# A change to a kernel

A Trainium2 kernel in raw Bass. Each change is traced through the code before it is run; then its result is given, and at the end why.

## The inputs

From the reference program:

~~~python
kernel_name = 'mk_gnn_preln_d4_gnn_r32_fa12d4'
~~~

The reference program's inputs, by name, type and shape:

~~~text
x: float32 [3125, 128]
src: int32 [100000]
dst: int32 [100000]
edge_attr_64: float32 [100000, 64]
edge_type_4: int32 [100000]
edge_weight: float32 [100000]
edge_weight1: float32 [100000, 1]
node_vec1: float32 [3125, 1]
L1_gnn_W: float32 [128, 128]
L1_gnn_att_src: float32 [8, 16]
L1_gnn_att_dst: float32 [8, 16]
L1_gnn_bias: float32 [128]
L2_gnn_W1: float32 [4, 128, 128]
L2_gnn_b1: float32 [128]
L2_gnn_W2: float32 [4, 128, 128]
L2_gnn_b2: float32 [128]
L2_gnn_W3: float32 [4, 128, 128]
L2_gnn_b3: float32 [128]
L3_gnn_Wq: float32 [128, 128]
L3_gnn_bq: float32 [128]
L3_gnn_Wk: float32 [128, 128]
L3_gnn_bk: float32 [128]
L3_gnn_Wv: float32 [128, 128]
L3_gnn_bv: float32 [128]
L3_gnn_We: float32 [64, 8]
L3_gnn_be: float32 [8]
L3_gnn_Wc1: float32 [1, 32]
L3_gnn_bc1: float32 [32]
L3_gnn_Wc2: float32 [32, 8]
L3_gnn_bc2: float32 [8]
L3_gnn_Wd1: float32 [1, 16]
L3_gnn_bd1: float32 [16]
L3_gnn_Wd2: float32 [16, 8]
L3_gnn_bd2: float32 [8]
L3_gnn_Wo: float32 [128, 128]
L3_gnn_bo: float32 [128]
L3_gnn_gamma: float32 [128]
L3_gnn_beta: float32 [128]
~~~

## The kernel

This version passes the check below. Parts that the changes do not touch are left out, as marked.

~~~python
import concourse.bass as bass
from concourse import mybir
from contextlib import ExitStack
F32 = mybir.dt.float32
I32 = mybir.dt.int32
BF16 = mybir.dt.bfloat16
ALU = mybir.AluOpType
ACT = mybir.ActivationFunctionType
AXX = mybir.AxisListType.X
P = 128
N = 3125
D = 128
W = -(-N // P)
NP = W * P
# ... lines 15 to 40 left out
S = sum(CAPS)
# ... lines 42 to 49 left out
class Chain:
    def __init__(self, engine, sem):
        self.engine, self.sem, self.n = engine, sem, 0
    def __call__(self, instruction):
        instruction.then_inc(self.sem, 1)
        self.n += 1
        self.engine.wait_ge(self.sem, self.n)
# ... lines 57 to 82 left out
def in_one_block(k, *stages):
    with k.nc.Block() as block:
        engines = {"sync": block.sync, "gpsimd": block.gpsimd, "vector": block.vector,
                   "scalar": block.scalar, "tensor": block.tensor}
        for name in engines:
            bodies = [stage[name] for stage in stages if name in stage]
            if bodies:
                @engines[name]
                def _(engine):
                    for body in bodies:
                        body(engine)
# ... lines 94 to 99 left out
def norm_steps(k, ctx, tag, src, dst, relu=True, loads=(), late=(), ahead=None, beside=None):
# ... lines 101 to 108 left out
    def vector(v):
# ... lines 110 to 120 left out
        if beside is not None:
            v.wait_ge(s_ld, 16 * len(loads))
            beside(v, step)
# ... lines 124 to 434 left out
def sort_by_dst(k, io, edges, unsorted):
# ... lines 436 to 442 left out
    with ExitStack() as ctx:
# ... lines 444 to 454 left out
        s_own, s_v, s_pos, s_list, s_back, s_kept, s_st, s_fin, s_z, s_w1 = (
            k.sem(f"sort_{name}") for name in ("own_made", "v", "places_made", "listed", "read_back", "kept",
                                               "stored", "reloaded", "dist_cleared", "dist_loaded"))
# ... lines 458 to 462 left out
        def if_unsorted(body):
            def run(engine):
                needed = engine.value_load(unsorted[0:1, 0:1], min_val=0, max_val=E)
                with engine.If(needed):
                    body(engine)
                with engine.Else():
                    engine.nop()
                engine.nop(nofuse=True)
# ... lines 471 to 540 left out
                         "gpsimd": if_unsorted(gpsimd), "sync": if_unsorted(sync)})
def attr_terms(k, io, ctx, unsorted, space):
    A = 64
    PAIRS = 4
    CHUNKS = 7
    GROUPS = EC // (2 * PAIRS * CHUNKS)
    per = 2 * PAIRS * CHUNKS
    chunks = GROUPS * CHUNKS
    attr = space[:, 0:2 * per * A].rearrange("p (q e a) -> p q e a", q=2, a=A)
    attr_t = k.sb(ctx, "attr_t", [P, 2, PAIRS, P])
    we2 = k.sb(ctx, "we_twice", [P, 2, HEADS])
    be = k.sb(ctx, "be_row", [1, per, HEADS])
    kept = k.sb(ctx, "attr_kept", [P, 2, per, HEADS])
    s_z, s_w = k.sem("attr_cleared"), k.sem("attr_weights_loaded")
    s_at = [k.sem(f"attr_loaded{q}") for q in range(2)]
    s_tr, s_cp, s_mm, s_ev = (k.sem(f"attr_{name}") for name in ("transposed", "copied", "terms_done", "terms_kept"))
    s_st = [k.sem(f"attr_terms_stored{q}") for q in range(2)]
    rest = E - (P - 1) * EC
    linear = k.nc.dram_tensor("attr_terms_by_edge", [P * EC, HEADS], F32).ap()
    view = linear.rearrange("(p e) r -> p e r", e=EC)
    turn_in = space[:, 0:TILE_COLS * HEADS].rearrange("p (c e h) -> p c e h", e=P, h=HEADS)
    turn_out = k.sb(ctx, "attr_turned", [P, 2, HEADS, P])
    whole, more = EC // P * P, EC - EC // P * P
    C7 = TILE_COLS // P
    s_back, s_turn, s_tkept = (k.sem(f"attr_{name}") for name in ("terms_read", "terms_turned", "turns_kept"))
    s_tst = [k.sem(f"attr_turns_stored{q}") for q in range(2)]
    def gpsimd(pool):
        pool.memset(we2[:, :, :], 0.0).then_inc(s_z, 1)
        pool.wait_ge(s_z, 1)
        pool.memset(attr[96:P, :, :, :], 0.0).then_inc(s_z, 1)
        pool.wait_ge(s_z, 2)
    def transposes(pe, c):
        g, n = divmod(c, CHUNKS)
        if n == 0:
            parts = sum(3 if h * per < rest else 2 for h in range(g % 2, g + 1, 2))
            pe.wait_ge(s_at[g % 2], 16 * parts)
        if c >= 2:
            pe.wait_ge(s_cp, c - 1)
        for a in range(PAIRS):
            e = n * 2 * PAIRS + 2 * a
            ins = pe.transpose(k.ps[c % 2][:, a * P:(a + 1) * P],
                               attr[:, g % 2, e:e + 2, :].rearrange("p a b -> p (a b)"), k.ident[:, :])
        ins.then_inc(s_tr, 1)
    def products(pe, c):
        g, n = divmod(c, CHUNKS)
        if n == 0:
            if g >= 2:
                pe.wait_ge(s_ev, g - 1)
            pe.matmul(k.ps[2 + g % 2][:, 0:per * HEADS], k.ones[0:1, :], be[:, :, :].rearrange("p e h -> p (e h)"),
                      start=True, stop=False)
        pe.wait_ge(s_cp, c + 1)
        for a in range(PAIRS):
            col = (n * PAIRS + a) * 2 * HEADS
            ins = pe.matmul(k.ps[2 + g % 2][:, col:col + 2 * HEADS], attr_t[:, c % 2, a, :],
                            we2[:, :, :].rearrange("p a b -> p (a b)"), start=False,
                            stop=n == CHUNKS - 1 and a == PAIRS - 1)
        ins.then_inc(s_mm, 1)
    def tensor(pe, first, last):
        if first == 0:
            pe.wait_ge(s_w, 48)
            transposes(pe, 0)
        for c in range(first, last):
            if c + 1 < chunks:
                transposes(pe, c + 1)
            products(pe, c)
    def scalar(act):
        for c in range(chunks):
            g, n = divmod(c, CHUNKS)
            act.wait_ge(s_tr, c + 1)
            if c >= 2:
                act.wait_ge(s_mm, c - 1)
            act.copy(attr_t[:, c % 2, :, :], k.ps[c % 2][:, :].rearrange("p (a b) -> p a b", b=P)).then_inc(s_cp, 1)
# ... lines 613 to 619 stand in the diff
            rows = P if c < EC // P else more
            for j in range(2):
                n = c * 2 + j
                if n >= 2:
                    pe.wait_ge(s_tkept, n - 1)
                for h in range(4):
                    ins = pe.transpose(k.ps[n % 2][:, h * P:h * P + rows], turn_in[0:rows, c, :, j * 4 + h],
                                       k.ident[0:rows, 0:rows])
                ins.then_inc(s_turn, 1)
    def keep_turns(act):
        for c in range(C7):
            rows = P if c < EC // P else more
            if c >= 2:
                act.wait_ge(s_tst[c % 2], 16 * (c // 2))
            for j in range(2):
                n = c * 2 + j
# ... lines 636 to 652 stand in the diff
            act.wait_ge(s_st[g % 2], 16 * (g // 2))
        act.copy(kept[:, g % 2, :, :], k.ps[2 + g % 2][:, 0:per * HEADS].rearrange("p (e h) -> p e h", h=HEADS))\
            .then_inc(s_ev, 1)
    def load(sp, table, g):
        q, e = g % 2, g * per
        if g >= 2:
            sp.wait_ge(s_tr, (g - 1) * CHUNKS)
        whole = table[0:(P - 1) * EC, :].rearrange("(p e) a -> p e a", e=EC)
        sp.dma_start(attr[0:112, q, :, :], whole[0:112, e:e + per, :]).then_inc(s_at[q], 16)
        sp.dma_start(attr[112:P - 1, q, :, :], whole[112:P - 1, e:e + per, :]).then_inc(s_at[q], 16)
        n = min(per, rest - e)
        if n > 0:
            at = (P - 1) * EC + e
            sp.dma_start(attr[P - 1:P, q, 0:n, :], table[at:at + n, :].rearrange("(p e) a -> p e a", p=1))\
                .then_inc(s_at[q], 16)
    def store(sp, g):
        sp.wait_ge(s_ev, g + 1)
        sp.dma_start(view[:, g * per:(g + 1) * per, :], kept[:, g % 2, :, :]).then_inc(s_st[g % 2], 16)
    def sync(sp):
        sp.wait_ge(s_z, 2)
        sp.dma_start(we2[0:A, 0, :], io["L3_gnn_We"]).then_inc(s_w, 16)
        sp.dma_start(we2[A:2 * A, 1, :], io["L3_gnn_We"]).then_inc(s_w, 16)
        with k.nc.allow_non_contiguous_dma(reason="one short row, once"):
            sp.dma_start(be[:, :, :], io["L3_gnn_be"].rearrange("(a b h) -> a b h", a=1, b=1)
                         .to_broadcast([1, per, HEADS])).then_inc(s_w, 16)
        needed = sp.value_load(unsorted[0:1, 0:1], min_val=0, max_val=E)
        def both(table):
            for g in range(GROUPS):
                load(sp, table, g)
                if g >= 2:
                    store(sp, g - 2)
            for g in range(GROUPS - 2, GROUPS):
                store(sp, g)
        with sp.If(needed):
            both(k.sorted_attr)
        with sp.Else():
            both(io["edge_attr_64"])
# ... lines 690 to 697 stand in the diff
PER_WINDOW = P // J
AJ = W * J
BATCH = 8
HALVES = 2
TURN = BATCH * HALVES
VISITS = -(-(TE + BLOCKS + W * (TURN - 1)) // P) * P
TO_KEY = 32
class BlockCounts:
    CHUNKS = [(n, min(PSUM_BANK, VISITS - n)) for n in range(0, VISITS, PSUM_BANK)]
    PREP, DEG_WINDOWS, DEG_PARTS = (4, 5, 6, 7), 3, 5
    def __init__(self, k, const, rows):
        self.k, self.rows = k, rows
        f16 = mybir.dt.float16
        C7 = TILE_COLS // P
        self.at_aj = k.sb(const, "block_iota", [P, W, J], f16)
        self.visit_no = k.sb(const, "visit_iota", [P, VISITS], f16)
        self.tile_at = k.sb(const, "tile_numbers", [P, C7])
        self.vals = k.sb(const, "tile_values", [P, 4, TILE_COLS], BF16)
        self.up = k.sb(const, "tiles_up", [P, 2, P], BF16)
        self.down = k.sb(const, "degrees_down", [P, 2, P])
        self.one16 = k.sb(const, "one_row", [1, P], BF16)
        self.last_f = k.sb(const, "tile_last", [P, C7])
        self.near_d = k.sb(const, "degree_iota", [P, self.DEG_PARTS * P], f16)
        self.level = k.sb(const, "level_starts", [P, 3])
        self.deg_level = k.sb(const, "degree_levels", [P, W])
        self.key = k.sb(const, "visit_key", [P, VISITS])
        self.low_src = k.sb(const, "visit_low_src", [P, VISITS], BF16)
        self.table = k.sb(const, "visit_banks", [1, VISITS // BATCH], I32)
        self.group_i = k.sb(const, "window_groups", [1, W + 1], I32)
        self.iota16 = k.sb(const, "count_iota", [P, P], BF16)
        self.zero = k.sb(const, "count_zero", [1, PSUM_BANK], BF16)
        self.full = k.sb(const, "full_tiles", [P, 2, 3])
        self.pick = k.sb(const, "first_tile_pick", [P, W + 1])
        with ExitStack() as prep:
            self.junk = k.sb(prep, "count_junk", [P, PSUM_BANK])
            self.win = k.sb(prep, "window_visits", [P, 4, W])
            self.win_i = k.sb(prep, "window_visits_i", [P, W], I32)
            self.col = k.sb(prep, "block_columns", [P, 2, 3])
            self.sel = k.sb(prep, "block_select", [P, W])
            self.first_of = k.sb(prep, "block_first_of_window", [P, 2])
            self.jump = k.sb(prep, "block_jumps", [P, 2, P], BF16)
            self.minus = k.sb(prep, "block_minus", [P, 2, P], BF16)
            self.place = k.sb(prep, "block_bank", [P, 2, P], BF16)
            self.past = k.sb(prep, "block_past", [P, 2, VISITS], BF16)
            self.tile = k.sb(prep, "visit_tile", [P, VISITS], f16)
            self.sel_tile = k.sb(prep, "visit_select", [P, C7, VISITS], BF16)
            self.vals_i = k.sb(prep, "tile_values_i", [P, TILE_COLS], I32)
            self.bank_f = k.sb(prep, "visit_bank", [1, VISITS])
            self.packed = k.sb(prep, "visit_packed_banks", [1, VISITS // BATCH])
        with ExitStack() as late:
            self.step_h = k.sb(late, "tile_steps_high", [P, C7, P], BF16)
            self.step_l = k.sb(late, "tile_steps_low", [P, C7, P + 1], BF16)
            self.last_b = k.sb(late, "tile_last_batch", [P, 2, C7])
            self.over = k.sb(late, "tiles_behind", [P, 2, C7, self.DEG_PARTS * P], BF16)
            self.inside = k.sb(late, "degree_inside", [P, W])
            self.upto = k.sb(late, "edges_up_to", [P, W])
            self.deg_junk = k.sb(late, "degree_junk", [P, PSUM_BANK])
        ring = ExitStack()
        self.hot_aj = k.sb(ring, "hot_block", [P, HALVES, BATCH, AJ], BF16)
        self.hot_s = k.sb(ring, "hot_low_src", [P, HALVES, BATCH, P], BF16)
        self.crow = k.sb(ring, "count_rows", [P, 2, W, P])
        ring.close()
        (self.s_io, self.s_cv, self.s_full, self.s_fsum, self.s_off, self.s_bank, self.s_sel, self.s_out, self.s_taken,
         self.s_up, self.s_steps, self.s_over, self.s_deg, self.s_in, self.s_upto, self.s_shift, self.s_hot, self.s_used,
         self.s_sum, self.s_row, self.s_z, self.s_dv) = (
            k.sem(f"count_{name}") for name in
            ("iotas", "v", "full_counted", "full_spread", "jumps_made", "past_made", "visits_selected", "prepared",
             "prepared_taken", "tiles_up", "steps_made", "behind_made", "degrees_summed", "degrees_inside", "upto_made",
             "degrees_shifted", "hot", "used", "window_summed", "row_copied", "zero_set", "degree_steps"))
        self.s_st = [k.sem(f"count_stored{q}") for q in range(2)]
        self.outs = [(what, c) for what in ("off", "key", "src", "bank") for c in range(len(self.CHUNKS))]
    def gpsimd(self, pool):
        C7 = TILE_COLS // P
# ... lines 771 to 787 left out
        C7 = TILE_COLS // P
# ... lines 789 to 868 left out
            v.tensor_copy(self.bank_f[:, cols], ps[0:1, :]).then_inc(self.s_taken, 1)
        v.wait_ge(self.s_taken, 4 * n)
        place = self.bank_f[0:1, :].rearrange("p (n g) -> p n g", g=BATCH)
        step(v.tensor_copy(self.packed[:, :], place[:, :, BATCH - 1]))
        for g in range(BATCH - 2, -1, -1):
            step(v.scalar_tensor_tensor(self.packed[:, :], self.packed[:, :], float(PER_WINDOW), place[:, :, g], ALU.mult,
                                        ALU.add))
        step(v.tensor_copy(self.table[:, :], self.packed[:, :]))
        v.nop(nofuse=True).then_inc(self.s_z, 1)
    def degrees(self, v):
        step = Chain(v, self.s_dv)
        self.stored(v)
        k, C7 = self.k, TILE_COLS // P
        half = TILE_COLS // 2
        step(v.memset(self.step_l[:, :, P:P + 1], 1.0))
        for n, to in ((0, self.step_h[:, :, :]), (1, self.step_l[:, :, 0:P])):
            for h in range(2):
                v.wait_ge(self.s_steps, n * 2 + h + 1)
                cols = slice(h * half, (h + 1) * half)
                step(v.tensor_tensor(self.deg_junk[:, 0:half], k.ps[4 + n * 2 + h][:, 0:half], self.vals[:, n, cols],
                                     ALU.subtract))
                for c in range(C7):
                    a, b = max(c * P, h * half), min((c + 1) * P, (h + 1) * half)
                    if a < b:
                        step(v.tensor_copy(to[:, c, a - c * P:b - c * P], self.deg_junk[:, a - h * half:b - h * half]))
        v.nop(nofuse=True).then_inc(self.s_upto, 1)
        def behind(n):
            if n >= 2:
                v.wait_ge(self.s_deg, (n - 1) * self.DEG_PARTS)
            step(v.tensor_scalar(self.last_b[:, n % 2, :], self.last_f[:, :], float(-n * self.DEG_PARTS * P), None, ALU.add))
            for c in range(C7):
                ins = v.tensor_scalar(self.over[:, n % 2, c, :], self.near_d[:, :], self.last_b[:, n % 2, c:c + 1], None,
                                      ALU.is_ge)
            ins.then_inc(self.s_over, 1)
        def inside(n):
            for w in range(n * self.DEG_PARTS, (n + 1) * self.DEG_PARTS):
                at = self.k.ps[self.PREP[w % 4]]
                v.wait_ge(self.s_deg, w + 1)
                v.tensor_scalar(self.deg_junk[:, w % 4 * P:(w % 4 + 1) * P], at[:, 0:P], self.deg_level[:, w:w + 1], None,
                                ALU.is_le, ALU.add, accum_out=self.inside[:, w:w + 1]).then_inc(self.s_in, 1)
                v.tensor_copy(self.upto[:, w:w + 1], at[:, P:P + 1]).then_inc(self.s_in, 1)
        parts = W // self.DEG_PARTS
        behind(0)
        for n in range(parts):
            if n + 1 < parts:
                behind(n + 1)
            inside(n)
        v.wait_ge(self.s_in, 2 * W)
        step(v.scalar_tensor_tensor(self.upto[:, :], self.upto[:, :], float(P), self.inside[:, :], ALU.mult, ALU.add))
        v.nop(nofuse=True).then_inc(self.s_upto, 1)
        v.wait_ge(self.s_shift, 1)
        step(v.tensor_tensor(k.deg[:, :], self.upto[:, :], k.ps[4][:, 0:W], ALU.subtract))
        v.nop(nofuse=True).then_inc(self.s_deg, 1)
    def first_tiles(self, pe):
        pe.wait_ge(self.s_full, 1)
        pe.matmul(self.k.ps[7][:, 0:W + 1], self.k.ones[:, :], self.pick[:, :], start=True, stop=True)\
            .then_inc(self.s_fsum, 1)
    def prepare_sums(self, pe):
        C7, n = TILE_COLS // P, len(self.CHUNKS)
        pe.wait_ge(self.s_bank, 1)
        for i, (what, c) in enumerate(self.outs):
            ps, cols = self.number(i)
            if i >= len(self.PREP):
                pe.wait_ge(self.s_taken, i - len(self.PREP) + 1)
            if i == n:
                pe.wait_ge(self.s_sel, 1)
            left = {"off": self.jump, "key": self.minus, "bank": self.place}.get(what)
            blocks = [(left[:, h, :], self.past[:, h, cols]) for h in range(2)] if left is not None else []
            values = [(self.vals[:, f, t * P:(t + 1) * P], self.sel_tile[:, t, cols])
                      for f in {"key": (0, 1, 2), "src": (3,)}.get(what, ()) for t in range(C7)]
            parts = blocks + values
# ... lines 940 to 946 stand in the diff
        pe.wait_ge(self.s_row, (W + 1) * PER_WINDOW)
        for n in range(2):
            for h in range(2):
                to = k.ps[4 + n * 2 + h]
                a, b = h * half, (h + 1) * half
                pe.matmul(to[:, 0:half], self.up[:, 0, :], self.vals[:, n, a:b], start=True, stop=False)
# ... lines 953 to 958 stand in the diff
            if at == 0:
                pe.wait_ge(self.s_over, part + 1)
            if w >= 4:
                pe.wait_ge(self.s_in, 2 * (w - 3))
            to = k.ps[self.PREP[w % 4]]
            cols = slice(at * P, (at + 1) * P)
            for c in range(C7):
                pe.matmul(to[:, 0:P + 1], self.over[:, part % 2, c, cols], self.step_l[:, c, :], start=c == 0, stop=False)
                pe.matmul(to[:, 0:P], self.over[:, part % 2, c, cols], self.step_h[:, c, :], start=False, stop=False)
            for n in range(2):
                ins = pe.matmul(to[:, 0:P], self.one16[:, :], self.vals[0:1, n, 0:P], start=False, stop=n == 1)
            ins.then_inc(self.s_deg, 1)
        pe.wait_ge(self.s_upto, 2)
        pe.matmul(k.ps[4][:, 0:W], self.down[:, 0, :], self.upto[:, :], start=True, stop=False)
        pe.matmul(k.ps[4][:, 1:W], self.down[:, 1, :], self.upto[:, 0:W - 1], start=False, stop=True)\
            .then_inc(self.s_shift, 1)
    def one_hots(self, v):
        every = v.value_load(self.group_i[0:1, W:W + 1], min_val=1, max_val=VISITS // TURN)
        with v.Fori(0, every) as m:
            for h in range(HALVES):
                v.wait_ge(self.s_used, m * HALVES + (h + 1))
                v.nop(nofuse=True)
                for n in range(BATCH):
                    v.tensor_scalar(self.hot_aj[:, h, n, :], self.at_aj[:, :, :].rearrange("p a j -> p (a j)"),
                                    self.key[:, bass.ds(m * TURN + (h * BATCH + n), 1)], None, ALU.is_equal)
                v.tensor_tensor(self.hot_s[:, h, :, :],
                                bc(self.low_src[:, bass.ds(m * TURN + h * BATCH, BATCH)].unsqueeze(2), [P, BATCH, P]),
                                bc(self.iota16[:, :].unsqueeze(1), [P, BATCH, P]), ALU.is_equal).then_inc(self.s_hot, 1)
    def sums(self, pe):
        k = self.k
        pe.wait_ge(self.s_z, 1)
        pe.sem_inc(self.s_used, HALVES)
        pe.sem_inc(self.s_row, PER_WINDOW)
        with pe.Fori(0, W) as w:
            first = pe.value_load(self.group_i[0:1, bass.ds(w, 1)], min_val=0, max_val=VISITS // TURN - 1)
            behind = pe.value_load(self.group_i[0:1, bass.ds(w + 1, 1)], min_val=1, max_val=VISITS // TURN)
            for b in range(PER_WINDOW):
                pe.wait_ge(self.s_row, w * PER_WINDOW + b + 1)
                pe.nop(nofuse=True)
                pe.matmul(k.ps[b][:, 0:AJ], self.zero[:, 0:P], self.zero[:, 0:AJ], start=True, stop=False)
            with pe.Fori(first, behind) as m:
                for h in range(HALVES):
                    banks = pe.value_load(self.table[0:1, bass.ds(m * HALVES + h, 1)], min_val=0,
                                          max_val=PER_WINDOW ** BATCH - 1)
                    pe.wait_ge(self.s_hot, m * HALVES + (h + 1))
                    pe.nop(nofuse=True)
                    for n in range(BATCH):
                        bank = banks // PER_WINDOW ** n
                        if n + 1 < BATCH:
                            bank = bank % PER_WINDOW
                        ins = pe.matmul(k.psum[:, bass.ds(bank * PSUM_BANK, AJ)], self.hot_s[:, h, n, :],
                                        self.hot_aj[:, h, n, :], start=False, stop=False)
                    ins.then_inc(self.s_used, 1)
            for b in range(PER_WINDOW):
                pe.matmul(k.ps[b][:, 0:AJ], self.zero[:, 0:P], self.zero[:, 0:AJ], start=False, stop=True)\
                    .then_inc(self.s_sum, 1)
    def over_windows(self, engine, body):
        with engine.Fori(0, W // 2) as i:
            for q in range(2):
                body(i * 2 + q, q, i)
        body(W - 1, 0, W // 2)
    def keep_rows(self, act):
        def keep(w, q, i):
            act.wait_ge(self.s_st[q], i * 16 + 16)
            for b in range(PER_WINDOW):
                act.wait_ge(self.s_sum, w * PER_WINDOW + b + 1)
                act.nop(nofuse=True)
                act.copy(self.crow[:, q, :, b * J:(b + 1) * J],
                         self.k.ps[b][:, 0:AJ].rearrange("p (a j) -> p a j", j=J)).then_inc(self.s_row, 1)
        self.over_windows(act, keep)
    def store_rows(self, sp):
        for s in self.s_st:
            sp.sem_inc(s, 16)
        def store(w, q, i):
            sp.wait_ge(self.s_row, (w + 2) * PER_WINDOW)
            sp.nop(nofuse=True)
# ... lines 1035 to 1041 stand in the diff
@own_semaphores
def sort_count_filter(k, io, first, inner, edges, h, tiles, rec, pos, unsorted):
    node, wgt, rows, rows1 = edges
    C7 = TILE_COLS // P
    per = PSUM_BANK // P
    space = k.sb(inner, "attr_space", [P, 2 * 56 * 64])
    attr = attr_terms(k, io, inner, unsorted, space)
    last = k.sb(inner, "last_row_pick", [P, P])
    idle = k.sb(inner, "src_idle", [P, EC])
    ranking = ExitStack()
    s_io, s_cv, s_pos, s_rows, s_turn, s_tile, s_last = (
        k.sem(name) for name in ("idle_made", "src_v", "src_places_made", "tile_rows_cast", "tiles_turned", "tiles_kept",
                                 "last_row_spread"))
    s_sent = k.pool_dma_sems("src_sent")
    counts = BlockCounts(k, inner, rows)
    key = k.sb(ranking, "src_key", [P, EC])
    typ = k.sb(ranking, "src_type", [P, EC])
    tmp = k.sb(ranking, "src_tmp", [P, EC], I32)
    rowsf = k.sb(ranking, "tile_rows_f", [P, 2, C7, P])
    light_key = k.sb(ranking, "light_key", [P, EC])
    pairs = pair_places(k, ranking, key[:, :], node[:, 1, :], tmp[:, :], typ[:, :], light_key[:, :],
                        rowsf[:, :, :, :].rearrange("p f c e -> p (f c e)"), (s_turn, 2))
    ranks = places(k, "sort_src", ranking, light_key[:, :], W, pos[:, :], idle[:, :], True, start=k.start_src, bank=6,
                   ready=s_pos, first=pairs["ranks"], spread=pairs["spread"], all_keys=key[:, :], where=tmp)
    ranking.close()
    inner.close()
    filter_sums = filter_stages(k, io, first, h, tiles, tiles[:, 2, 0:EC], counts)
    def gpsimd(pool):
        attr["gpsimd"](pool)
        pool.iota(idle[:, :], [[1, EC]], base=TT * P, channel_multiplier=0,
                  allow_small_or_imprecise_dtypes=True).then_inc(s_io, 1)
        counts.gpsimd(pool)
        pool.wait_ge(k.s_list_pads, 16 * CH)
        pool.wait_ge(s_pos, 1)
        send_edges(pool, s_sent, rec, pos, k.list_src)
    def vector(v):
        for f in range(2):
            v.tensor_copy(rowsf[:, f, :, :], rows[:, f, :, :]).then_inc(s_rows, 1)
        v.tensor_scalar(last[:, :], k.pid[:, 0:1].to_broadcast([P, P]), float(P - 1), None, ALU.is_equal)\
            .then_inc(s_rows, 1)
        step = Chain(v, s_cv)
        step(v.tensor_copy(typ[:, :], node[:, 2, :]))
        step(v.tensor_copy(rec[:, :, 3], node[:, 1, :]))
        step(v.scalar_tensor_tensor(rec[:, :, 0], rec[:, :, 3], float(TYPES), typ[:, :], ALU.mult, ALU.add))
        step(v.tensor_copy(rec[:, :, 1], node[:, 0, :]))
        step(v.tensor_copy(rec[:, :, 2], wgt))
        high_part(v, step, key[:, :], tmp[:, :], node[:, 0, :])
        v.wait_ge(s_io, 1)
        ranks["vector"](v)
        v.wait_ge(s_last, 1)
        counts.prepare(v)
        counts.one_hots(v)
    def scalar(act):
        for f in range(3):
            for h, n in ((0, PSUM_BANK), (1, TILE_COLS - PSUM_BANK)):
                act.wait_ge(s_turn, f + 1)
# ... lines 1098 to 1103 stand in the diff
                pe.wait_ge(s_rows, f + 1)
            for c in range(C7):
                ins = pe.transpose(k.ps[2 * f + c // per][:, c % per * P:(c % per + 1) * P],
                                   rowsf[:, f, c, :] if f < 2 else rows1[:, c, :], k.ident[:, :])
            ins.then_inc(s_turn, 1)
        pe.wait_ge(s_rows, 3)
        pe.wait_ge(s_tile, 6)
        for h, n in ((0, PSUM_BANK), (1, TILE_COLS - PSUM_BANK)):
            ins = pe.matmul(k.ps[4 + h][:, 0:n], last[:, :], tiles[:, 1, h * PSUM_BANK:h * PSUM_BANK + n],
                            start=True, stop=True)
        ins.then_inc(s_last, 1)
        attr["tensor"](pe, 0, 16)
        pairs["tensor"](pe)
        attr["tensor"](pe, 16, 60)
        ranks["tensor"](pe)
# ... lines 1119 to 1131 stand in the diff
    H1 = 16
    wd1 = k.sb(ctx, "wd1_all", [P, H1])
    bd1 = k.sb(ctx, "bd1_all", [P, H1])
    wd2 = k.sb(ctx, "wd2_all", [P, H1 * HEADS])
    bd2 = k.sb(ctx, "bd2_all", [P, HEADS])
    hid = k.sb(ctx, "dist_hidden", [P, 2, EC])
    dterm = k.sb(ctx, "dist_term", [P, HEADS, EC])
    s_w, s_hid, s_ac, s_st = (k.sem("dist_weights_loaded"), k.sem("dist_hidden_made"), k.sem("dist_steps"),
                              k.sem("dist_stored"))
    flat = lambda name: io[name].rearrange("a b -> (a b)").partition_broadcast(P)
    vec = lambda name: io[name].partition_broadcast(P)
    loads = [(wd1, flat("L3_gnn_Wd1")), (bd1, vec("L3_gnn_bd1")), (wd2, flat("L3_gnn_Wd2")), (bd2, vec("L3_gnn_bd2"))]
    def hidden(act, units):
        for j in units:
            if j == 0:
                act.wait_ge(s_w, 16 * len(loads))
            if j >= 2:
                act.wait_ge(s_ac, HEADS * (j - 1))
            act.activation(hid[:, j % 2, :], dist, ACT.Relu, bias=bd1[:, j:j + 1], scale=wd1[:, j:j + 1]).then_inc(s_hid, 1)
    def vector(v):
        for j in range(H1):
            v.wait_ge(s_hid, j + 1)
            for h in range(HEADS):
                weight = wd2[:, j * HEADS + h:j * HEADS + h + 1]
                if j == 0:
                    ins = v.tensor_scalar(dterm[:, h, :], hid[:, 0, :], weight, bd2[:, h:h + 1], ALU.mult, ALU.add)
                else:
                    v.wait_ge(s_ac, (j - 1) * HEADS + h + 1)
                    ins = v.scalar_tensor_tensor(dterm[:, h, :], hid[:, j % 2, :], weight, dterm[:, h, :],
                                                 ALU.mult, ALU.add)
                ins.then_inc(s_ac, 1)
    def load(sp):
        for to, what in loads:
            sp.dma_start(to[:, :], what).then_inc(s_w, 16)
    def store(sp):
        sp.wait_ge(s_ac, HEADS * H1)
        sp.dma_start(k.dist_terms, dterm[:, :, :]).then_inc(s_st, 16)
    def stored(sp):
        sp.wait_ge(s_st, 16)
    return {"load": load, "vector": vector, "scalar": hidden, "store": store, "stored": stored, "units": H1,
            "room": dterm[:, :, :].rearrange("p h e -> p (h e)"), "left": (s_st, 16)}
def by_step(ap):
    return ap.rearrange("p (c g) -> p g c", c=CH)
def in_loop_order(ap):
    return ap.rearrange("p (g c) -> p g c", c=CH)
def visits(k, ctx, tiles):
    win = k.sb(ctx, "visit_window", [P, T])
    win_src = k.win_src
    node = k.sb(ctx, "visit_nodes", [P, 2, T])
    past = k.sb(ctx, "visit_past", [P, 2, T])
    from_b = k.sb(ctx, "visit_starts", [P, W + 1])
    tile_no = k.sb(ctx, "visit_number", [P, T])
    packed = k.sb(ctx, "visit_packed", [1, T // G])
    s_v, s_past, s_win, s_src, s_dst, s_ws = (k.sem(f"visit_{name}") for name in
                                              ("v", "past", "windows", "src", "dst", "src_windows"))
    def vector(v):
        step = Chain(v, s_v)
        step(v.memset(win[:, :], 1.0))
        step(v.tensor_tensor_scan(tile_no[:, :], win[:, :], win[:, :], -1.0, ALU.mult, ALU.add))
        step(v.tensor_tensor(from_b[:, :], k.first_dst[:, :], k.iota[:, 0:W + 1], ALU.add))
        v.memset(win[:, :], 0.0).then_inc(s_win, 1)
        v.memset(win_src[:, :], -1.0).then_inc(s_ws, 1)
        v.tensor_copy(node[:, 0, :], tiles[:, 0, 0:T]).then_inc(s_src, 1)
        v.tensor_copy(node[:, 1, :], tiles[:, 1, 0:T]).then_inc(s_dst, 1)
        for b in range(1, W):
            mask = past[:, b % 2, :]
            if b >= 3:
                v.wait_ge(s_src, b - 1)
                v.wait_ge(s_dst, b - 1)
            v.tensor_scalar(mask, tile_no[:, :], from_b[:, b:b + 1], None, ALU.is_ge).then_inc(s_past, 1)
            v.wait_ge(s_win, b)
# ... lines 1203 to 1335 left out
def window_sums(k, tag, stream, shares, loads=(), beside=None):
    steps = T // (R * G)
    with ExitStack() as ctx:
# ... lines 1339 to 1345 left out
        def gpsimd(pool):
            gather_nodes(k, pool, beside.run.nodes, k.node_rows, s_node)
# ... lines 1348 to 1362 left out
        def vector(v):
# ... lines 1364 to 1379 left out
            beside.terms(v)
            v.wait_ge(s_ld, 16 * len(loads))
            for n in range(OwnRows.PARTS):
                for r in range(R):
                    group(steps - OwnRows.PARTS + n, r)
                beside.part(v, n)
            v.wait_ge(beside.s_part, 2 * OwnRows.PARTS)
# ... lines 1387 to 1407 left out
        in_one_block(k, {"gpsimd": gpsimd, "sync": sync, "vector": vector, "tensor": tensor, "scalar": beside.exp})
# ... lines 1409 to 1527 left out
def slot_rows(k, ctx, room, left):
    C7 = -(-T // P)
# ... lines 1530 to 1537 left out
    s_tr, s_kept, s_set, s_wall, s_st = (k.sem(f"slots_{name}") for name in ("turned", "kept", "set", "walls", "stored"))
    per = PSUM_BANK // P
    wide = lambda c: min(P, T - c * P)
    bank = k.ps[7]
# ... lines 1542 to 1545 left out
    def turn(pe, m):
# ... lines 1547 to 1608 left out
    return {"turn": turn, "batches": len(batches), "turn_ends": turn_ends, "scalar": scalar, "ends_of_chunks": ends_of_chunks,
            "walls": walls, "sync": sync}
class PairBlocks:
# ... lines 1612 to 1640 left out
    def sums(self, pe, a, q, p):
        for j in self.part(p):
            b, place = self.window(j), (q * S + j) % self.PLACES
            if j == self.first[b]:
                pe.wait_ge(self.s_kept, a * KD + (b + 1))
            pe.wait_ge(self.s_hot, a * (2 * S) + (2 * j + 2))
            pe.nop(nofuse=True)
            pe.matmul(self.bank(b), self.hot_d[:, place, :], self.hot_w[:, place, :], start=j == self.first[b],
                      stop=j + 1 == self.first[b + 1]).then_inc(self.s_used, 1)
# ... lines 1650 to 1665 left out
        sp.nop(nofuse=True)
# ... lines 1667 to 1684 left out
def edge_rows(k, tag, table_src, cols_src, by_dst, cols_dst, consume, finish, turned, run, spread=False, keep_rows=None,
              pick=None, picked=None, beside=None):
    steps = T // (R * G)
    AHEAD = R - 1
    with ExitStack() as ctx:
# ... lines 1690 to 1692 left out
        pairs = beside(ctx) if beside is not None else None
# ... lines 1694 to 1700 left out
        def over_groups(engine, body):
            if pairs is None:
                with engine.Fori(0, steps // 2) as j:
# ... lines 1704 to 1711 left out
            with engine.Fori(0, half) as j:
# ... lines 1713 to 1732 left out
        def vector(v):
# ... lines 1734 to 1742 left out
            def group(n, r, i, par, pair):
# ... lines 1744 to 1758 left out
                if r == 2:
                    turned.scan(v, i)
                    run.sums(v, i, par)
# ... lines 1762 to 1764 left out
            run.sums(v, steps, steps % 2)
# ... lines 1766 to 1768 left out
            run.sums(v, steps + 1, (steps + 1) % 2)
# ... lines 1770 to 1801 left out
        def tensor(pe):
# ... lines 1803 to 1807 left out
            def group(n, r, i, par, pair):
# ... lines 1809 to 1820 left out
                if r == 2:
                    pe.wait_ge(run.s_out, i * 2 + 4)
                    turned.turn(pe, i, par)
                if pair is not None:
                    pairs.sums(pe, *pair[0:3])
# ... lines 1826 to 1828 left out
            turned.turn(pe, steps, steps % 2)
# ... lines 1830 to 1899 left out
class Turned:
# ... lines 1901 to 1919 left out
    def end(self, which, chunks):
        n = len(range(*chunks.indices(CH)))
        return bc(self.ends[0:1, which, chunks].unsqueeze(1), [1, HEADS, n])
# ... lines 1923 to 1934 left out
        sp.nop(nofuse=True)
# ... lines 1936 to 1948 left out
    def turn(self, pe, i, par):
# ... lines 1950 to 1970 left out
        later, earlier = slice(1, CH), slice(0, CH - 1)
# ... lines 1972 to 1996 left out
        both = lambda make: [make(f).then_inc(self.s_v, 1) for f in range(2)]
# ... lines 1998 to 2006 left out
        later, earlier = slice(1, CH), slice(0, CH - 1)
# ... lines 2008 to 2025 left out
class RunningSums:
    FLOOR = -120.0
    def __init__(self, k, tag, ctx, turned, room):
# ... lines 2029 to 2036 left out
        (self.s_set, self.s_drop, self.s_exp, self.s_sum, self.s_back, self.s_out, self.s_st, self.s_join, self.s_end,
         self.s_factor, self.s_row, self.s_col, self.s_far, self.s_code, self.s_hot, self.s_less, self.s_part,
         self.s_seen) = (
            k.sem(f"{tag}_{name}") for name in
            ("set", "dropped", "factors", "summed", "turned_back", "staged", "stored", "join_steps", "ends", "join_factors",
# ... lines 2042 to 2074 left out
    def sums(self, v, i, par):
        q = 1 - par
        v.wait_ge(self.s_exp, i + 1)
        v.wait_ge(self.s_back, i + 1)
        v.wait_ge(self.s_sum, i + 1)
        v.nop(nofuse=True)
        v.tensor_tensor_scan(self.sum[:, q, :], self.drop[:, 0:P], self.drop[:, P:2 * P], self.sum[:, 1 - q, P - 1:P],
                             ALU.mult, ALU.add).then_inc(self.s_sum, 1)
# ... lines 2083 to 2100 left out
        sp.nop(nofuse=True)
# ... lines 2102 to 2179 left out
        self.both = k.sb(ctx, f"{tag}_node_less", [P, 2, W, HEADS])
    def of_nodes(self, v, tops, sums):
        k, both = self.k, self.both
# ... lines 2183 to 2195 left out
        step(v.tensor_tensor(sums, both[:, 0, :, :], both[:, 1, :, :], ALU.add))
# ... lines 2197 to 2215 left out
class ToSlots:
# ... lines 2217 to 2221 left out
    def turn(self, pe, n):
# ... lines 2223 to 2238 left out
def filter_stages(k, io, ctx, h, tiles, dist, counted):
# ... lines 2240 to 2272 left out
    def load(sp, w, free):
        if free:
            sp.wait_ge(s_used[w % U], free)
        sp.dma_start(cnt[:, w % U, :], k.counts[w, :, :]).then_inc(s_ld[w % U], 16)
# ... lines 2277 to 2281 left out
    def sync(sp):
# ... lines 2283 to 2291 left out
        terms["stored"](sp)
# ... lines 2293 to 2312 left out
        for p, bank in enumerate(bank_order[r]):
# ... lines 2314 to 2350 left out
    def tensor(pe):
        for r in range(ROUNDS):
            for n, w in enumerate(of_src[r]):
# ... lines 2354 to 2371 left out
                if r == ROUNDS - 1 and 4 <= n < 4 + 2 * slots["batches"] and n % 2 == 0:
                    slots["turn"](pe, (n - 4) // 2)
# ... lines 2374 to 2377 left out
def layer_gat(k, io):
# ... lines 2379 to 2384 left out
    with ExitStack() as outer:
# ... lines 2386 to 2392 left out
        before = outer.enter_context(ExitStack())
        edge = k.sb(before, "pair_edges", [P, W * S, RS])
        pair_iota = k.sb(before, "pair_iota", [P, BLOCK])
        with ExitStack() as ctx:
# ... lines 2397 to 2411 left out
            norm = norm_steps(k, ctx, "ln1", k.x, h, loads=loads, late=late, beside=score_columns)
# ... lines 2413 to 2430 left out
        with ExitStack() as ctx:
            edge_rows(k, "l1_edges", t_src, D + HEADS, by_dst, AD, consume, finish, turned, run, spread=True, keep_rows=kept,
                      beside=lambda inner: PairBlocks(k, inner, edge, pair_iota))
        before.close()
        with ExitStack() as ctx:
            share = k.sb(ctx, "l1_shares", [P, T, HEADS])
            with ExitStack() as inner:
# ... lines 2438 to 2450 left out
                def tensor(pe):
                    run.turned_ends(pe, TG % 2, False)
                    run.turn_codes(pe, range(4))
                    for n in range(ToSlots.STEPS):
                        pe.wait_ge(shares.s_exp, -(-(n + 1) * ToSlots.U * Turned.PIECES // TG))
                        to_share.turn(pe, n)
# ... lines 2457 to 2460 left out
            sums = k.sb(ctx, "l1_sums", [P, 2, W, HEADS])
# ... lines 2462 to 2464 left out
            window_sums(k, "l1_sum", kept, share,
                        loads=[(h2[:, :, :], rows_in(t_src)[:, :, 0:D]),
                               (bias[:, :], io["L1_gnn_bias"].partition_broadcast(P))],
                        beside=OwnRows(k, "l1", run, sums[:, 0, :, :], sums[:, 1, :, :], by_dst[:, :, HEADS:2 * HEADS],
                                       h2[:, :, :], bias))
            def finish(v, step):
                per_head = lambda ap: bc(ap.unsqueeze(3), [P, W, HEADS, C])
                step(v.tensor_tensor(h2[:, :, :], h2[:, :, :], feature_sums(k), ALU.add))
                step(v.tensor_tensor(heads(h2[:, :, :]), heads(h2[:, :, :]), per_head(sums[:, 1, :, :]), ALU.mult))
# ... lines 2474 to 2476 left out
def layer_relational(k, io):
# ... lines 2478 to 2486 left out
    after = [slots[n * (len(slots) - 4) // (FIXED * R)] for n in range(FIXED * R)]
    table = nc.dram_tensor("l2_table", [NP, TYPES * D], F32).ap()
    with ExitStack() as ctx:
# ... lines 2490 to 2514 left out
        def turn(pe):
# ... lines 2516 to 2548 left out
        in_one_block(k, {name: norm[name] for name in ("sync", "vector", "scalar")},
                     {"tensor": turn, "vector": keep_turned, "scalar": keep_total}, {"sync": norm["loaded"]})
# ... lines 2551 to 2564 left out
        number = lambda engine: engine.value_load(supers_i[0:1, 0:1], min_val=FIXED + 1, max_val=SUPERS)
# ... lines 2566 to 2687 left out
def layer_attention(k, io, out):
    nc = k.nc
    t_q = nc.dram_tensor("l3_q", [NP, D], F32).ap()
    with ExitStack() as outer:
# ... lines 2692 to 2701 left out
        with ExitStack() as ctx:
# ... lines 2703 to 2725 left out
            with ExitStack() as inner:
                whole = EC // P * P
                with ExitStack() as first:
# ... lines 2729 to 2748 left out
                    norm = norm_steps(k, first, "ln3", k.x, h, loads=loads, late=late, beside=ends)
# ... lines 2750 to 2822 left out
def program(nc, io, out):
    with ExitStack() as ctx:
        k = Core(nc)
        k.psum = ctx.enter_context(nc.psum_tensor("psum", [P, 8 * PSUM_BANK], F32))
# ... lines 2827 to 2834 left out
        k.before = k.sb(ctx, "before", [P, P])
# ... lines 2836 to 2843 left out
        k.counts = nc.dram_tensor("counts", [W, P, NP], F32).ap()
        k.attr_terms = nc.dram_tensor("attr_terms", [P, TILE_COLS // P, HEADS, P], F32).ap()
# ... lines 2846 to 2884 left out
def kernel(**inputs):
# ... lines 2886 to 2891 left out
    for name in _INS:
        a = _np.ascontiguousarray(inputs[name])
        arrays[f"in_{name}"] = a
        io[name] = nc.dram_tensor(f"in_{name}", a.shape, _mybir.dt.from_np(a.dtype), kind="ExternalInput").ap()
# ... lines 2896 to 2899 left out
~~~

## The check

Each version is built for the chip and then run in the instruction-level simulator with its race detector on. The run must end, and the outputs must be finite and agree with the reference within bounds. A version can fail by a data race, a semaphore race, a deadlock, NaN or inf, wrong values, a read of memory that it has not written, or a refusal by the build. The simulator fills memory that was never written with NaN and refuses most reads of bytes that still belong to an earlier tile. The race detector takes semaphore waits and drains, with what follows from them, as order. Queue order serves between TensorE's matmuls and transposes, except in the row-tile case below; on another engine it does not order a compute instruction's write after an earlier compute instruction's read, whatever the distance. It also counts as data races, when nothing orders them, two engines on one PSUM bank and 32-partition quadrant, reads included; two matmuls from different row tiles of one tiling mode into one bank and quadrant; and two Pool instructions in which different Q7 cores both read or both write the same 16 partitions, the cores being counted from each operand's start partition. A wait on an engine's compute instruction covers its earlier compute instructions. Most reads of SBUF or PSUM bytes last written under another tensor's name are refused, padding included.

## Change 1, to the kernel above

~~~diff
--- before.py
+++ after.py
@@ -613,7 +613,6 @@
             if n == 1 and g > 0:
                 keep(act, g - 1)
         keep(act, GROUPS - 1)
-        keep_turns(act)
     def turn(pe):
         pe.wait_ge(s_back, 32)
         for c in range(C7):
@@ -636,17 +635,21 @@
                 act.wait_ge(s_turn, n + 1)
                 act.copy(turn_out[:, c % 2, j * 4:(j + 1) * 4, 0:rows],
                          k.ps[n % 2][:, :].rearrange("p (h t) -> p h t", t=P)[:, :, 0:rows]).then_inc(s_tkept, 1)
-    def store_turns(sp):
+        turns_stored(act)
+    def turns_stored(engine):
+        for q in range(2):
+            engine.wait_ge(s_tst[q], 16 * len(range(q, C7, 2)))
+    def read_back(sp):
         sp.dma_start(turn_in[:, 0:EC // P, :, :],
                      linear[0:whole * P, :].rearrange("(c q e) h -> q c e h", q=P, e=P)).then_inc(s_back, 16)
         sp.dma_start(turn_in[0:more, EC // P, :, :],
                      linear[whole * P:EC * P, :].rearrange("(q e) h -> q e h", e=P)).then_inc(s_back, 16)
+    def store_turns(sp):
         for c in range(C7):
             rows = P if c < EC // P else more
             sp.wait_ge(s_tkept, (c + 1) * 2)
             sp.dma_start(k.attr_terms[:, c, :, 0:rows], turn_out[:, c % 2, :, 0:rows]).then_inc(s_tst[c % 2], 16)
-        for q in range(2):
-            sp.wait_ge(s_tst[q], 16 * len(range(q, C7, 2)))
+        turns_stored(sp)
     def keep(act, g):
         act.wait_ge(s_mm, (g + 1) * CHUNKS)
         if g >= 2:
@@ -690,8 +693,8 @@
         sp.nop(nofuse=True)
         for q in range(2):
             sp.wait_ge(s_st[q], 16 * (GROUPS // 2))
-        store_turns(sp)
-    return {"gpsimd": gpsimd, "tensor": tensor, "turn": turn, "scalar": scalar, "sync": sync, "chunks": chunks,
+        read_back(sp)
+    return {"gpsimd": gpsimd, "tensor": tensor, "turn": turn, "scalar": scalar, "sync": sync, "keep_turns": keep_turns, "store_turns": store_turns, "chunks": chunks,
             "kept": s_tkept, "groups": C7 * 2}
 J = 16
 BLOCKS = NP // J
@@ -940,7 +943,7 @@
             for m, (left, right) in enumerate(parts):
                 ins = pe.matmul(ps, left, right, start=m == 0, stop=m == len(parts) - 1)
             ins.then_inc(self.s_out, 1)
-    def degree_sums(self, pe):
+    def degree_sums(self, pe, beside):
         k, C7 = self.k, TILE_COLS // P
         half = TILE_COLS // 2
         pe.wait_ge(self.s_up, 1)
@@ -953,6 +956,7 @@
                 more = min(b + P, TILE_COLS) - (a + P)
                 pe.matmul(to[:, 0:more], self.up[:, 1, :], self.vals[:, n, a + P:a + P + more], start=False, stop=True)\
                     .then_inc(self.s_steps, 1)
+        beside(pe)
         pe.wait_ge(self.s_upto, 1)
         for w in range(W):
             part, at = divmod(w, self.DEG_PARTS)
@@ -1035,7 +1039,6 @@
             sp.dma_start(self.k.counts[:, :, bass.ds(w * P, P)].rearrange("a p d -> p a d"), self.crow[:, q, :, :])\
                 .then_inc(self.s_st[q], 16)
         self.over_windows(sp, store)
-        self.stored(sp)
     def stored(self, engine):
         for q in range(2):
             engine.wait_ge(self.s_st[q], 16 * len(range(q, W, 2)) + 16)
@@ -1098,6 +1101,7 @@
                 act.copy(tiles[:, f, h * PSUM_BANK:h * PSUM_BANK + n], k.ps[2 * f + h][:, 0:n]).then_inc(s_tile, 1)
         attr["scalar"](act)
         counts.keep_rows(act)
+        attr["keep_turns"](act)
     def tensor(pe):
         for f in range(3):
             if f < 2:
@@ -1119,13 +1123,14 @@
         attr["tensor"](pe, 60, attr["chunks"])
         counts.first_tiles(pe)
         counts.prepare_sums(pe)
-        attr["turn"](pe)
+        counts.sums(pe)
+        counts.degree_sums(pe, attr["turn"])
         pe.wait_ge(attr["kept"], attr["groups"])
-        counts.sums(pe)
-        counts.degree_sums(pe)
     def sync(sp):
         attr["sync"](sp)
         counts.store_rows(sp)
+        attr["store_turns"](sp)
+        counts.stored(sp)
     in_one_block(k, {"gpsimd": gpsimd, "vector": vector, "scalar": scalar, "tensor": tensor, "sync": sync},
                  filter_sums)
 def dist_terms(k, io, ctx, dist):
~~~

### Trace

1. The diff, hunk by hunk.
 - `scalar` of `attr_terms`: `keep_turns(act)` is removed after `keep(act, GROUPS - 1)`.
 - `store_turns` is split into `read_back` (DMAs into `turn_in`, `s_back`) and `store_turns` (`turn_out` to `k.attr_terms`, `s_tst`). `turns_stored` is factored out and also called by `keep_turns`.
 - `sync` of `attr_terms` now ends in `read_back(sp)`, and two more closures are returned.
 - `degree_sums` takes `beside` and runs it after the `s_steps` matmuls (banks 4 to 7), before `s_upto`.
 - `store_rows` loses its final `self.stored(sp)`.
 - Act runs `keep_rows`, then `keep_turns`.
 - PE runs `sums`, then `degree_sums(pe, attr["turn"])`, then the `attr["kept"]` wait.
 - SP runs `attr["sync"]`, `store_rows`, `store_turns`, `counts.stored`.

2. Names. `keep_turns`, `store_turns` and `turn` are closures over the same `turn_in`, `turn_out`, `s_turn`, `s_tkept`, `s_tst`. `turn_in` is a view of `space`, so the bytes keep one tensor name. Operands are unchanged: transposes from SBUF to PSUM, Act copies from PSUM to SBUF, DMAs from SBUF. No buffer is added, so space does not move.

3. Could the new order deadlock? W is 25 and `PER_WINDOW` is 8. PE's first `sums` needs `s_z` from Vector and its own `sem_inc` of 8 on `s_row`. Act's `keep_rows` needs `s_st[q]` at 16 for the first window of each parity, given by `sp.sem_inc(s, 16)`. SP reaches that after `read_back`, which waits for nothing later. Each trip, PE raises `s_sum` by 8, Act raises `s_row` by 8, and SP stores at `(w + 2) * 8`: 16 at w=0, 112 at w=12, 208 at w=24. PE then needs 26 * 8 = 208 on `s_row`, which is 8 + 200.

4. The tail of that chain. PE transposes after `s_back` reaches 32 (two DMAs, already issued). Groups 0 and 1 need no `s_tkept`; group 2 needs 1, and so on. Act, past `keep_rows`, waits `s_turn` n+1; from c=2 it waits `s_tst[c % 2]` at `16 * (c // 2)`. SP, past `store_rows`, stores at `(c + 1) * 2`. Vector's `degrees` waits for the row stores, not for the turns. The chain moves forward with no cycle in the printed lines.

5. Do the relocated transposes collide in banks 0 and 1? `pe.wait_ge(self.s_row, (W + 1) * PER_WINDOW)` puts every `keep_rows` read of banks 0 to 7 before them. Beside them Vector reads banks 4 to 7, which are different banks. Act's `keep_turns` reads of bank n%2 are followed by PE writes only after `s_tkept` n-1. The final wait on `attr["kept"]` covers the last reads before the filter's PE work. These places are closed.

6. Now the removed block between `prepare_sums` and `sums`. The old PE queue ran `attr["turn"](pe)` with `pe.wait_ge(s_back, 32)`, then `pe.wait_ge(attr["kept"], attr["groups"])`, before `counts.sums(pe)`. Both carried order from Act: `s_back` came from SP after `store`, which waits `s_ev`; `s_tkept` came from Act behind `keep(act, GROUPS - 1)`. Is another wait left that orders the last `keep` before `sums`?

7. Which banks does attr leave to be read? Chunk copies read `k.ps[c % 2]`; `pe.wait_ge(s_cp, c + 1)` in `products` covers all of them through the last chunk. `keep(act, g)` reads `k.ps[2 + g % 2]`. `keep(g - 1)` runs at n == 1 of group g, so later `s_cp` counts from Act cover every group up to GROUPS-2. For example, `keep(0)` precedes the copy of chunk 9, and PE waits for 10 on `s_cp` in `products(9)`. Only `keep(GROUPS - 1)` comes after the last `s_cp`. The wait `16 * (GROUPS // 2)` on both parities takes GROUPS as even, so that read is of bank 3.

8. What does PE do after the last `products`, which raises `s_mm` and so lets that `keep` start? It runs `first_tiles` (wait `s_full`, bank 7), `prepare_sums` (waits `s_bank`, `s_taken`, `s_sel`) and `sums` (wait `s_z`, then `s_row` already met by PE's own increment). At w=0, b=3 it issues `pe.matmul(k.ps[b][:, 0:AJ], self.zero[:, 0:P], ...)` into bank 3, all four quadrants.

9. Can any of these waits carry the keep? The copy signals only `s_ev`. `s_ev` is waited on by `products` for g-1 at most (up to GROUPS-2, so not the last) and by SP's `store`. From SP it leads to `s_st`, waited on by Act and SP, and to `s_back`, waited on only by `turn`. Act's next signals are `s_row` from `keep_rows`, whose first copy needs `s_sum` from PE after the racing matmuls. SP's `sem_inc` on the counts' `s_st` comes after `read_back`, but that semaphore is waited on by Act and SP here and by Vector only in `degrees`. Part of `prepare` and of `counts.gpsimd` is left out. The attr semaphores are local to `attr_terms`, whose remaining text and diff show every use, and Act and SP emit nothing else between. Nothing orders Act's bank 3 read before PE's bank 3 write.

10. The PSUM page of the Trainium skill says two engines on one bank and quadrant are not arbitrated by the hardware and raise a collision; a semaphore guard is required. Queue order on PE says nothing about Act. The distance through `prepare_sums` makes an overlap in time unlikely, but the detector goes by order, not by time.

11. Other removed order. `stored` leaves `store_rows` but is called at the end of SP's new list, so the count stores still precede the filter's loads there. `turn_out` is protected for Act and SP by `turns_stored`; whether the filter's Vector writes bytes of the closed `inner` stack early is in lines left out.

12. Weighing: no hang, no space change, and values likely right in practice. The unordered pair is Act's last `kept` copy from bank 3 against the zeroing matmul of `sums` into bank 3, present on every schedule as missing order. A data race report is the expected first failure.

Verdict before the run: it fails with a data race (chance of passing: 8 in 100).

### Result

The version failed with a data race.

~~~text
PsumBankConflict: PSUM bank conflict (core 0): PE WRITE(psum) and the earlier Activation READ(psum) both use PSUM bank 3, partitions 0-31, and nothing orders them: the earlier instruction is Activation instruction #144 and engine PE is only synchronized with Activation instructions through #143.
Prior Instruction I-14719 : ACT TensorCopy wait:S[attr_terms_stored1]>=96 out=[dt.float32@attr_kept_set+448:[[896, 128], [1, 448]]] in=[dt.float32@psum_set+1536:[[4096, 128], [1, 448]]]  update:S[attr_terms_kept]++1
Current Instruction I-16288 :  PE Matmult out=[dt.float32@psum_set+1536:[[4096, 128], [1, 400]]] in=[dt.bfloat16@count_zero_set:[[512, 1], [1, 400]], dt.bfloat16@count_zero_set:[[512, 1], [1, 128]]] start_tensor_calc=True stop_tensor_calc=False tile_size=(32, 128) tile_position=(0, 0) 
~~~

## Trying a fix

Steps 7 to 9 found this fault. I-14719 is `keep(act, 13)`: its 96 is `16 * (13 // 2)`. I-16288 is the zeroing matmul of `sums` at `b` = 3; PE knows Activation only through #143, not #144. PE must wait for `s_ev` at `GROUPS` before `sums`.

~~~diff
--- before.py
+++ after.py
@@ -696,5 +696,5 @@
         read_back(sp)
     return {"gpsimd": gpsimd, "tensor": tensor, "turn": turn, "scalar": scalar, "sync": sync, "keep_turns": keep_turns, "store_turns": store_turns, "chunks": chunks,
-            "kept": s_tkept, "groups": C7 * 2}
+            "kept": s_tkept, "groups": C7 * 2, "terms_kept": s_ev, "term_groups": GROUPS}
 J = 16
 BLOCKS = NP // J
@@ -1124,4 +1124,5 @@
         counts.first_tiles(pe)
         counts.prepare_sums(pe)
+        pe.wait_ge(attr["terms_kept"], attr["term_groups"])
         counts.sums(pe)
         counts.degree_sums(pe, attr["turn"])
~~~

Every `keep` raises `s_ev` once, so `GROUPS` covers the last read of bank 3 and everything Act issued before it. That `keep` needs only `s_mm` and finished stores, both available before PE waits, so no cycle arises and no space is added. The remaining risk is a second fault behind this one: the filter stage reuses the bytes of `inner`, now live longer, and some of its writers are in left-out lines. Chance of passing: 82 in 100.

The patched version passed the check.

The run confirms that the wait on `s_ev` orders the last `keep` before `sums`, and it showed no second fault; the patched version was not run on a chip. The patch cures the fault and keeps the change. It gives up the overlap of that copy with the zeroing of banks 0 to 2, since the wait stands before all of `sums`. One reason in the try is loose: the store of group 11, which the last `keep` waits for, need not have finished when PE reaches its wait. No cycle arises, because that store needs nothing that PE does later.

## Why change 1 failed

The rule is in the check and in the Trainium skill's PSUM page: two engines on one bank and quadrant need a semaphore between them. Before the change, the waits in `attr["turn"](pe)` and on `attr["kept"]` stood ahead of `sums` and supplied it. An overlap on a chip would raise `PSUM_COLLISION` or spoil the copied terms; with `prepare_sums` between, overlap is probably rare (not run).

The trace in hindsight. The forecast was right, by the right cause; steps 7 to 9 decided it, and they hold but for one phrase. Step 9 calls the attr semaphores local to `attr_terms`, but `s_tkept` is returned as `attr["kept"]` and PE waits on it in `sort_count_filter`; that wait now stands after `sums`, so it does not order the pair. Step 7 took GROUPS as even from the `s_st` wait, and the 96 in the message agrees. Step 9 rested partly on left-out text of `prepare` and `counts.gpsimd`; the message settles that nothing there orders the pair.

Step 4 is too narrow on one point: `degrees` does wait for the turns indirectly, because PE raises `s_deg` only after `beside(pe)`. That closes no cycle, since the turns wait for nothing that Vector does after that. The patched version settles the doubts on deadlock and on the filter's early writes in step 11, for the simulator only.

To carry over. When a block with waits is moved later on one engine's queue, list which other engines' PSUM accesses, reads and writes, those waits ordered, and check that the code now running first in each such bank and quadrant is still ordered after them, directly or through a chain of waits.
